# A change to a kernel

A Trainium2 kernel in raw Bass. Each change is traced through the code before it is run; then its result is given, and at the end why.

## The inputs

From the reference program:

~~~python
kernel_name = 'mk_prb_d1_jaxref_r8_0ee447'
~~~

The reference program's inputs, by name, type and shape:

~~~text
L0_attn_hidden_states: float32 [8, 256, 512]
L0_attn_Wq: float32 [4096, 512]
L0_attn_bq: float32 [4096]
L0_attn_Wk: float32 [1024, 512]
L0_attn_bk: float32 [1024]
L0_attn_Wv: float32 [1024, 512]
L0_attn_bv: float32 [1024]
L0_attn_Wo: float32 [512, 4096]
L0_attn_M: float32 [8, 128, 128]
L0_attn_z: float32 [8, 128]
L0_ffn_w: int8 [512, 512]
L0_ffn_w_scale: float32 [512, 512]
L0_ffn_b: float32 [512]
~~~

## The kernel

This version passes the check below.

~~~python
from contextlib import ExitStack
import concourse.bass as bass
from concourse import mybir
F32 = mybir.dt.float32
F32R = mybir.dt.float32r
BF16 = mybir.dt.bfloat16
I8 = mybir.dt.int8
I32 = mybir.dt.int32
ALU = mybir.AluOpType
ACT = mybir.ActivationFunctionType
AX = mybir.AxisListType
LN_EPS = 1e-5
DEN_EPS = 1e-6
def retrieval_and_dense(nc, x_d, xT_d, WqT_d, bq_d, WoT_d, MT_d, z_d, w_d, wscale_d, b_d, out_d):
    P = 128
    T, _, HID = x_d.shape
    G, D = z_d.shape
    R, K, _, E = WqT_d.shape
    HALF = E // 2
    GH = G // 2
    SLOTS = 6
    FIRST_ALIASED = T - 2 * (SLOTS - 1)
    LEAD = 5
    SRING = 5
    XRING = 4
    POOL_HEADS = (0, 2, 4, 6)
    DVE_HEADS = (1, 3, 5, 7)
    assert P == D and HID == 512 and HALF == 512 and R == 4 and T == 16 and G == 8 and K == 4
    with ExitStack() as ctx:
        def sb(name, shape, dt=F32):
            return ctx.enter_context(nc.sbuf_tensor(name, shape, dt))
        def bank(name):
            return ctx.enter_context(nc.psum_tensor(name, [P, 512], F32))
        def sem(name):
            return ctx.enter_context(nc.semaphore(name))
        x = sb("x", [P, T, HID])
        stage_own = sb("stage_own", [P, 2 * HID])
        xT = sb("xT", [P, XRING, K, P])
        xT_hi = sb("xT_hi", [P, 2, K, P], F32R)
        xT_lo = sb("xT_lo", [P, 2, K, P], F32R)
        WqT_hi = sb("WqT_hi", [P, K, E], F32R)
        WqT_lo = sb("WqT_lo", [P, K, E], F32R)
        wd_hi = sb("wd_hi", [P, K, HID], F32R)
        wd_lo = sb("wd_lo", [P, K, HID], F32R)
        P_hi = sb("P_hi", [P, G, HID], F32R)
        P_lo = sb("P_lo", [P, G, HID], F32R)
        Wo_sum = sb("Wo_sum", [P, 2, HID])
        MT = sb("MT", [P, G, D])
        bq_b = sb("bq_b", [P, E])
        z_b = sb("z_b", [P, E])
        b_b = sb("b_b", [P, HID])
        sbuf_s = sb("s", [P, SRING, E])
        ebuf = sb("ebuf", [P, 2, E])
        aT_hi = sb("aT_hi", [P, 2, G, P], F32R)
        aT_lo = sb("aT_lo", [P, 2, G, P], F32R)
        wd_raw = sb("wd_raw", [P, K, HID])
        w_words = sb("w_words", [P, K, HID // 4], I32)
        mean_b = sb("mean_b", [P, 2, P])
        ident = sb("ident", [P, P])
        neg_half = sb("neg_half", [P, 1])
        stats = sb("stats", [P, 2, 6])
        meanvar = sb("meanvar", [P, T, 2])
        vareps = sb("vareps", [P, T])
        rstd = sb("rstd", [P, T])
        den = sb("den", [P, G])
        den_e = sb("den_e", [P, G])
        rden = sb("rden", [P, 2, G])
        warm_b = sb("warm_b", [P, HID], BF16)
        warm_r = P_hi[:, 0, :]
        w_i8 = w_words[:].bitcast(I8)
        WqT_raw = sbuf_s[:, 0:K, :]
        w_f32 = ebuf[:].rearrange("p r (a n) -> p (r a) n", n=HID)
        def stage(n):
            s = n % SLOTS
            if s == SLOTS - 1:
                return stage_own[:]
            t = FIRST_ALIASED + 2 * s
            return x[:, t:t + 2, :].rearrange("p t c -> p (t c)")
        q_ps = [bank("q0_ps"), bank("q1_ps")]
        dense_ps = bank("dense_ps")
        aT_ps = [bank("aT0_ps"), bank("aT1_ps")]
        attn_ps = [bank("attn0_ps"), bank("attn1_ps")]
        mean_ps = bank("mean_ps")
        def q_bank(t, h):
            return attn_ps[h] if t == 1 else q_ps[h]
        def last_attn_ps(c):
            return [attn_ps[(T - 1) % 2], q_ps[0]][c][:, 0:HID // 2]
        x_in = [sem(f"x_in{t}") for t in range(T)]
        xT_in = [sem(f"xT_in{t}") for t in range(T)]
        wq_in = [sem(f"wq_in{k}") for k in range(K)]
        stage_in = [sem(f"stage_in{s}") for s in range(SLOTS)]
        w_in, wscale_in, bq_in, z_in, b_in, M_in = (
            sem(n) for n in ("w_in", "wscale_in", "bq_in", "z_in", "b_in", "M_in"))
        warm_set = sem("warm_set")
        consts_set = sem("consts_set")
        stats_set = sem("stats_set")
        meanvar_ready = sem("meanvar_ready")
        vareps_ready = sem("vareps_ready")
        rstd_ready = sem("rstd_ready")
        mean_filled = sem("mean_filled")
        mean_copied = sem("mean_copied")
        xc_by_dve = sem("xc_by_dve")
        xc_by_pool = sem("xc_by_pool")
        xT_hi_ready = sem("xT_hi_ready")
        xT_lo_ready = sem("xT_lo_ready")
        wq_hi_ready = sem("wq_hi_ready")
        wq_lo_by_dve = sem("wq_lo_by_dve")
        wq_lo_by_pool = sem("wq_lo_by_pool")
        w_cast = sem("w_cast")
        wd_by_pool = sem("wd_by_pool")
        wd_by_dve = sem("wd_by_dve")
        wd_hi_ready = sem("wd_hi_ready")
        wd_lo_ready = sem("wd_lo_ready")
        pool_pairs = sem("pool_pairs")
        pool_summed = sem("pool_summed")
        dve_pairs = sem("dve_pairs")
        dve_summed = sem("dve_summed")
        P_filled = sem("P_filled")
        P_hi_ready = sem("P_hi_ready")
        P_lo_ready = sem("P_lo_ready")
        q_filled = sem("q_filled")
        q_biased = sem("q_biased")
        qneg_ready = sem("qneg_ready")
        exp_ready = sem("exp_ready")
        s_ready = sem("s_ready")
        sz_ready = sem("sz_ready")
        den_ready = sem("den_ready")
        den_e_ready = sem("den_e_ready")
        rden_ready = sem("rden_ready")
        a_ready = sem("a_ready")
        b_added = sem("b_added")
        dense_filled = sem("dense_filled")
        dense_added = sem("dense_added")
        aT_filled = sem("aT_filled")
        aT_hi_ready = sem("aT_hi_ready")
        aT_lo_ready = sem("aT_lo_ready")
        attn_filled = sem("attn_filled")
        attn_added = sem("attn_added")
        stored = sem("stored")
        block = ctx.enter_context(nc.Block())
        def wait_pairs(eng, g):
            if g in POOL_HEADS:
                eng.wait_ge(pool_pairs, POOL_HEADS.index(g) + 1)
            else:
                eng.wait_ge(dve_pairs, DVE_HEADS.index(g) + 1)
        def wait_summed(eng, g):
            if g in POOL_HEADS:
                eng.wait_ge(pool_summed, POOL_HEADS.index(g) + 1)
            else:
                eng.wait_ge(dve_summed, DVE_HEADS.index(g) + 1)
        def halves(h):
            return slice(h * HALF, (h + 1) * HALF)
        @block.sync
        def _(sp):
            def load_x(t):
                sp.dma_start(x[:, t, :], x_d[t]).then_inc(x_in[t], 16)
            def load_xT(t):
                if t >= XRING:
                    sp.wait_ge(xT_lo_ready, t - XRING + 1)
                sp.dma_start(xT[:, t % XRING, :, :].rearrange("p k r -> p (k r)"), xT_d[t]).then_inc(xT_in[t], 16)
            def load_wq(k):
                sp.dma_start(WqT_raw[:, k, :], WqT_d[0, k]).then_inc(wq_in[k], 16)
            def load_wo(n):
                g, j = n // 2, n % 2
                if n >= SLOTS:
                    old = (n - SLOTS) // 2
                    if n % 2 == 1:
                        wait_pairs(sp, old)
                    else:
                        wait_summed(sp, old)
                sp.dma_start(stage(n), WoT_d[g][:, j * 2 * HID:(j + 1) * 2 * HID]).then_inc(stage_in[n % SLOTS], 16)
            load_x(0)
            load_xT(0)
            load_wq(0)
            load_x(1)
            load_xT(1)
            for k in range(1, K):
                load_wq(k)
            sp.dma_start(w_words[:], w_d).then_inc(w_in, 16)
            sp.dma_start(wd_raw[:], wscale_d).then_inc(wscale_in, 16)
            sp.dma_start(bq_b[:], bq_d.unsqueeze(0).to_broadcast([P, E])).then_inc(bq_in, 16)
            load_x(2)
            load_xT(2)
            sp.dma_start(MT[:], MT_d).then_inc(M_in, 16)
            sp.dma_start(z_b[:].rearrange("p (g d) -> p g d", g=G),
                         z_d.unsqueeze(0).to_broadcast([P, G, D])).then_inc(z_in, 16)
            load_wo(0)
            load_wo(1)
            sp.dma_start(b_b[:], b_d.unsqueeze(0).to_broadcast([P, HID])).then_inc(b_in, 16)
            load_x(3)
            load_xT(3)
            for n in range(2, 6):
                load_wo(n)
            load_x(4)
            load_xT(4)
            for n in range(6, 12):
                load_wo(n)
            load_x(5)
            load_xT(5)
            for n in range(12, 16):
                load_wo(n)
            for t in range(6, T):
                n = max(n for n in range(2 * G) if n % SLOTS == (t - FIRST_ALIASED) // 2)
                if n % 2 == 1:
                    wait_pairs(sp, n // 2)
                else:
                    wait_summed(sp, n // 2)
                load_x(t)
                load_xT(t)
                if t >= 10:
                    sp.wait_ge(attn_added, t - 9)
                    sp.dma_start(out_d[t - 10], x[:, t - 10, :]).then_inc(stored, 16)
            for t in range(T - 10, T - 1):
                sp.wait_ge(attn_added, t + 1)
                sp.dma_start(out_d[t], x[:, t, :]).then_inc(stored, 16)
            for c in range(2):
                cols = slice(c * HID // 2, (c + 1) * HID // 2)
                sp.wait_ge(attn_added, T + c)
                sp.dma_start(out_d[T - 1][:, cols], x[:, T - 1, cols]).then_inc(stored, 16)
            sp.wait_ge(stored, 16 * (T + 1))
        @block.gpsimd
        def _(pool):
            def rstd_of(t):
                pool.wait_ge(vareps_ready, t + 1)
                nc.gpsimd.tensor_tensor(rstd[:, t:t + 1], vareps[:, t:t + 1], neg_half[:], ALU.pow
                                        ).then_inc(rstd_ready, 1)
            def center(t):
                pool.wait_ge(mean_copied, t - 1)
                pool.wait_ge(xT_in[t], 16)
                nc.gpsimd.tensor_tensor(xT[:, t % XRING, :, :], xT[:, t % XRING, :, :],
                                        mean_b[:, t % 2, :].unsqueeze(1).to_broadcast([P, K, P]), ALU.subtract
                                        ).then_inc(xc_by_pool, 1)
            def split_wq_lo(k):
                pool.wait_ge(wq_hi_ready, k + 2)
                nc.gpsimd.tensor_tensor(WqT_lo[:, k, :], WqT_raw[:, k, :], WqT_hi[:, k, :].bitcast(F32), ALU.subtract
                                        ).then_inc(wq_lo_by_pool, 1)
            def scale_w():
                pool.wait_ge(wscale_in, 16)
                pool.wait_ge(w_cast, 1)
                nc.gpsimd.tensor_tensor(wd_raw[:, :K // 2, :], w_f32[:, :K // 2, :], wd_raw[:, :K // 2, :], ALU.mult
                                        ).then_inc(wd_by_pool, 1)
            def sum_wo(g):
                i = POOL_HEADS.index(g)
                first, second = stage(2 * g), stage(2 * g + 1)
                pool.wait_ge(stage_in[2 * g % SLOTS], 16 * (2 * g // SLOTS + 1))
                pool.wait_ge(stage_in[(2 * g + 1) % SLOTS], 16 * ((2 * g + 1) // SLOTS + 1))
                nc.gpsimd.tensor_tensor(first, first, second, ALU.add).then_inc(pool_pairs, 1)
                pool.wait_ge(pool_pairs, i + 1)
                if g >= 2:
                    pool.wait_ge(P_filled, g - 1)
                nc.gpsimd.tensor_tensor(Wo_sum[:, g % 2, :], first[:, :HID], first[:, HID:], ALU.add
                                        ).then_inc(pool_summed, 1)
            def times_z(t, h):
                if t == 0 and h == 0:
                    pool.wait_ge(z_in, 16)
                pool.wait_ge(s_ready, 2 * t + h + 1)
                nc.gpsimd.tensor_tensor(ebuf[:, t % 2, halves(h)], sbuf_s[:, t % SRING, halves(h)],
                                        z_b[:, halves(h)], ALU.mult).then_inc(sz_ready, 1)
            def add_b(t):
                if t == 0:
                    pool.wait_ge(b_in, 16)
                pool.wait_ge(dense_added, t + 1)
                nc.gpsimd.tensor_tensor(x[:, t, :], x[:, t, :], b_b[:], ALU.add).then_inc(b_added, 1)
            nc.gpsimd.memset(neg_half[:], -0.5).then_inc(consts_set, 1)
            nc.gpsimd.memset(ident[:], 0.0).then_inc(consts_set, 1)
            pool.wait_ge(consts_set, 2)
            nc.gpsimd.affine_select(out=ident[:], in_=ident[:], compare_op=ALU.not_equal, fill=1.0,
                                    base=0, pattern=[[-1, P]], channel_multiplier=1).then_inc(consts_set, 1)
            split_wq_lo(1)
            rstd_of(0)
            rstd_of(1)
            split_wq_lo(3)
            scale_w()
            center(2)
            rstd_of(2)
            sum_wo(0)
            times_z(0, 0)
            times_z(0, 1)
            add_b(0)
            center(3)
            sum_wo(2)
            times_z(1, 0)
            times_z(1, 1)
            add_b(1)
            rstd_of(3)
            center(4)
            times_z(2, 0)
            sum_wo(4)
            times_z(2, 1)
            add_b(2)
            rstd_of(4)
            sum_wo(6)
            times_z(3, 0)
            times_z(3, 1)
            add_b(3)
            rstd_of(5)
            center(5)
            times_z(4, 0)
            times_z(4, 1)
            add_b(4)
            for t in range(LEAD, T):
                if t + 1 < T:
                    rstd_of(t + 1)
                    center(t + 1)
                times_z(t, 0)
                times_z(t, 1)
                add_b(t)
        @block.scalar
        def _(act):
            def copy_mean(t):
                act.wait_ge(mean_filled, t + 1)
                if t >= 4:
                    act.wait_ge(xc_by_pool, t - 3)
                nc.scalar.activation(mean_b[:, t % 2, :], mean_ps[:, 0:P], ACT.Copy
                                     ).then_inc(mean_copied, 1)
            def copy_xT_hi(t):
                if t < 2:
                    act.wait_ge(xc_by_dve, t + 1)
                else:
                    act.wait_ge(xc_by_pool, t - 1)
                    act.wait_ge(dense_filled, t - 1)
                nc.scalar.activation(xT_hi[:, t % 2, :, :], xT[:, t % XRING, :, :], ACT.Copy
                                     ).then_inc(xT_hi_ready, 1)
            def copy_wq_hi(k, cols):
                act.wait_ge(wq_in[k], 16)
                nc.scalar.activation(WqT_hi[:, k, cols], WqT_raw[:, k, cols], ACT.Copy).then_inc(wq_hi_ready, 1)
            def cast_w():
                act.wait_ge(w_in, 16)
                for j in range(2):
                    ks = slice(j * K // 2, (j + 1) * K // 2)
                    nc.scalar.activation(w_f32[:, ks, :], w_i8[:, ks, :], ACT.Copy).then_inc(w_cast, 1)
            def copy_wd_hi():
                for j in range(2):
                    ks = slice(j * K // 2, (j + 1) * K // 2)
                    act.wait_ge([wd_by_pool, wd_by_dve][j], 1)
                    nc.scalar.activation(wd_hi[:, ks, :], wd_raw[:, ks, :], ACT.Copy).then_inc(wd_hi_ready, 1)
            def exp_of(t, h):
                act.wait_ge(q_biased, 2 * t + h + 1)
                if t < 2:
                    act.wait_ge([wd_by_pool, wd_by_dve][t], 1)
                else:
                    act.wait_ge(den_ready, t - 1)
                e = ebuf[:, t % 2, halves(h)]
                nc.scalar.activation(e, sbuf_s[:, t % SRING, halves(h)], ACT.Relu, scale=-1.0).then_inc(qneg_ready, 1)
                act.wait_ge(qneg_ready, 2 * t + h + 1)
                nc.scalar.activation(e, e, ACT.Exp, scale=-1.0).then_inc(exp_ready, 1)
            def copy_P_hi(g):
                act.wait_ge(P_filled, g + 1)
                nc.scalar.activation(P_hi[:, g, :], attn_ps[g % 2][:], ACT.Copy).then_inc(P_hi_ready, 1)
            def make_a(t):
                act.wait_ge(rden_ready, t + 1)
                act.wait_ge(sz_ready, 2 * t + 2)
                for g in range(G):
                    a_g = sbuf_s[:, t % SRING, g * D:(g + 1) * D]
                    last = nc.scalar.activation(a_g, a_g, ACT.Copy, scale=rden[:, t % 2, g:g + 1])
                last.then_inc(a_ready, 1)
            def copy_aT_hi(t):
                for h in range(2):
                    act.wait_ge(aT_filled, 2 * t + h + 1)
                    if t >= 2:
                        act.wait_ge(attn_filled, t - 1)
                    nc.scalar.activation(aT_hi[:, t % 2, h * GH:(h + 1) * GH, :].rearrange("p g r -> p (g r)"),
                                         aT_ps[h][:], ACT.Copy).then_inc(aT_hi_ready, 1)
            copy_wq_hi(0, halves(0))
            copy_xT_hi(0)
            copy_wq_hi(0, halves(1))
            copy_xT_hi(1)
            for k in range(1, K):
                copy_wq_hi(k, slice(0, E))
            cast_w()
            copy_mean(2)
            copy_wd_hi()
            exp_of(0, 0)
            exp_of(0, 1)
            exp_of(1, 0)
            exp_of(1, 1)
            copy_xT_hi(2)
            make_a(0)
            copy_mean(3)
            copy_P_hi(0)
            copy_xT_hi(3)
            exp_of(2, 0)
            copy_P_hi(1)
            make_a(1)
            exp_of(2, 1)
            copy_P_hi(2)
            copy_mean(4)
            exp_of(3, 0)
            copy_P_hi(3)
            exp_of(3, 1)
            make_a(2)
            copy_xT_hi(4)
            copy_P_hi(4)
            exp_of(4, 0)
            copy_P_hi(5)
            copy_mean(5)
            exp_of(4, 1)
            make_a(3)
            copy_xT_hi(5)
            copy_aT_hi(0)
            copy_P_hi(6)
            copy_P_hi(7)
            copy_aT_hi(1)
            for t in range(LEAD, T):
                if t > LEAD:
                    copy_aT_hi(t - 4)
                if t + 1 < T:
                    copy_mean(t + 1)
                exp_of(t, 0)
                if t + 1 < T:
                    copy_xT_hi(t + 1)
                exp_of(t, 1)
                make_a(t - 1)
            make_a(T - 1)
            for t in range(T - 4, T):
                copy_aT_hi(t)
        @block.vector
        def _(dve):
            def statistics(t):
                dve.wait_ge(x_in[t], 16)
                if t >= 2:
                    dve.wait_ge(meanvar_ready, t - 1)
                nc.vector.bn_stats(stats[:, t % 2, :], x[:, t, :]).then_inc(stats_set, 1)
            def mean_and_variance(t):
                dve.wait_ge(stats_set, t + 1)
                nc.vector.bn_aggr(meanvar[:, t, :], stats[:, t % 2, :]).then_inc(meanvar_ready, 1)
            def variance_eps(t):
                dve.wait_ge(meanvar_ready, t + 1)
                nc.vector.tensor_scalar_add(vareps[:, t:t + 1], meanvar[:, t, 1:2], LN_EPS).then_inc(vareps_ready, 1)
            def moments(t):
                statistics(t)
                mean_and_variance(t)
                variance_eps(t)
            def center(t):
                dve.wait_ge(mean_filled, t + 1)
                dve.wait_ge(xT_in[t], 16)
                nc.vector.tensor_tensor(xT[:, t % XRING, :, :], xT[:, t % XRING, :, :],
                                        mean_ps[:, 0:P].unsqueeze(1).to_broadcast([P, K, P]),
                                        ALU.subtract).then_inc(xc_by_dve, 1)
            def split_xT_lo(t):
                dve.wait_ge(xT_hi_ready, t + 1)
                if t >= 2:
                    dve.wait_ge(dense_filled, t - 1)
                nc.vector.tensor_tensor(xT_lo[:, t % 2, :, :], xT[:, t % XRING, :, :],
                                        xT_hi[:, t % 2, :, :].bitcast(F32), ALU.subtract).then_inc(xT_lo_ready, 1)
            def split_wq_lo(k, cols, hi_by):
                dve.wait_ge(wq_hi_ready, hi_by)
                nc.vector.tensor_tensor(WqT_lo[:, k, cols], WqT_raw[:, k, cols], WqT_hi[:, k, cols].bitcast(F32),
                                        ALU.subtract).then_inc(wq_lo_by_dve, 1)
            def scale_w():
                dve.wait_ge(wscale_in, 16)
                dve.wait_ge(w_cast, 2)
                nc.vector.tensor_tensor(wd_raw[:, K // 2:, :], w_f32[:, K // 2:, :], wd_raw[:, K // 2:, :], ALU.mult
                                        ).then_inc(wd_by_dve, 1)
            def split_wd_lo(j):
                ks = slice(j * K // 2, (j + 1) * K // 2)
                dve.wait_ge(wd_hi_ready, j + 1)
                nc.vector.tensor_tensor(wd_lo[:, ks, :], wd_raw[:, ks, :], wd_hi[:, ks, :].bitcast(F32), ALU.subtract
                                        ).then_inc(wd_lo_ready, 1)
            def sum_wo(g):
                i = DVE_HEADS.index(g)
                first, second = stage(2 * g), stage(2 * g + 1)
                dve.wait_ge(stage_in[2 * g % SLOTS], 16 * (2 * g // SLOTS + 1))
                dve.wait_ge(stage_in[(2 * g + 1) % SLOTS], 16 * ((2 * g + 1) // SLOTS + 1))
                nc.vector.tensor_tensor(first, first, second, ALU.add).then_inc(dve_pairs, 1)
                dve.wait_ge(dve_pairs, i + 1)
                if g >= 2:
                    dve.wait_ge(P_filled, g - 1)
                nc.vector.tensor_tensor(Wo_sum[:, g % 2, :], first[:, :HID], first[:, HID:], ALU.add
                                        ).then_inc(dve_summed, 1)
            def split_P_lo(g):
                dve.wait_ge(P_hi_ready, g + 1)
                nc.vector.tensor_tensor(P_lo[:, g, :], attn_ps[g % 2][:], P_hi[:, g, :].bitcast(F32), ALU.subtract
                                        ).then_inc(P_lo_ready, 1)
            def add_bias(t, h):
                if t == 0 and h == 0:
                    dve.wait_ge(bq_in, 16)
                if h == 0:
                    dve.wait_ge(rstd_ready, t + 1)
                    if t >= SRING:
                        dve.wait_ge(aT_filled, 2 * (t - SRING) + 2)
                dve.wait_ge(q_filled, 2 * t + h + 1)
                nc.vector.scalar_tensor_tensor(sbuf_s[:, t % SRING, halves(h)], q_bank(t, h)[:], rstd[:, t:t + 1],
                                               bq_b[:, halves(h)], ALU.mult, ALU.add).then_inc(q_biased, 1)
            def make_s(t, h):
                s = sbuf_s[:, t % SRING, halves(h)]
                dve.wait_ge(exp_ready, 2 * t + h + 1)
                nc.vector.scalar_tensor_tensor(s, s, 0.0, ebuf[:, t % 2, halves(h)], ALU.max, ALU.add
                                               ).then_inc(s_ready, 1)
            def denominator(t):
                dve.wait_ge(sz_ready, 2 * t + 2)
                nc.vector.reduce_sum(den[:], ebuf[:, t % 2, :].rearrange("p (g d) -> p g d", g=G), AX.X
                                     ).then_inc(den_ready, 1)
                dve.wait_ge(den_ready, t + 1)
                nc.vector.tensor_scalar_add(den_e[:], den[:], DEN_EPS).then_inc(den_e_ready, 1)
                dve.wait_ge(den_e_ready, t + 1)
                if t >= 2:
                    dve.wait_ge(a_ready, t - 1)
                nc.vector.reciprocal(rden[:, t % 2, :], den_e[:]).then_inc(rden_ready, 1)
            def add_dense(t):
                dve.wait_ge(dense_filled, t + 1)
                nc.vector.scalar_tensor_tensor(x[:, t, :], dense_ps[:], rstd[:, t:t + 1], x[:, t, :],
                                               ALU.mult, ALU.add).then_inc(dense_added, 1)
            def split_aT_lo(t):
                for h in range(2):
                    dve.wait_ge(aT_hi_ready, 2 * t + h + 1)
                    if t >= 2:
                        dve.wait_ge(attn_filled, t - 1)
                    gs = slice(h * GH, (h + 1) * GH)
                    nc.vector.tensor_tensor(aT_lo[:, t % 2, gs, :].rearrange("p g r -> p (g r)"), aT_ps[h][:],
                                            aT_hi[:, t % 2, gs, :].rearrange("p g r -> p (g r)").bitcast(F32),
                                            ALU.subtract).then_inc(aT_lo_ready, 1)
            def add_attn(t):
                dve.wait_ge(attn_filled, t + 1)
                dve.wait_ge(b_added, t + 1)
                nc.vector.tensor_tensor(x[:, t, :], attn_ps[t % 2][:], x[:, t, :], ALU.add).then_inc(attn_added, 1)
            nc.vector.memset(warm_r.bitcast(F32), 0.0).then_inc(warm_set, 1)
            nc.vector.memset(warm_b[:], 0.0).then_inc(warm_set, 1)
            moments(0)
            center(0)
            split_wq_lo(0, halves(0), 1)
            split_xT_lo(0)
            split_wq_lo(0, halves(1), 2)
            moments(1)
            center(1)
            split_xT_lo(1)
            split_wq_lo(2, slice(0, E), 4)
            moments(2)
            scale_w()
            split_wd_lo(0)
            split_wd_lo(1)
            add_bias(0, 0)
            add_bias(0, 1)
            add_bias(1, 0)
            make_s(0, 0)
            add_bias(1, 1)
            make_s(0, 1)
            split_xT_lo(2)
            add_dense(0)
            moments(3)
            denominator(0)
            make_s(1, 0)
            make_s(1, 1)
            sum_wo(1)
            add_dense(1)
            split_P_lo(0)
            denominator(1)
            split_xT_lo(3)
            add_bias(2, 0)
            split_P_lo(1)
            add_bias(2, 1)
            sum_wo(3)
            moments(4)
            make_s(2, 0)
            split_P_lo(2)
            make_s(2, 1)
            add_dense(2)
            add_bias(3, 0)
            split_P_lo(3)
            denominator(2)
            add_bias(3, 1)
            make_s(3, 0)
            sum_wo(5)
            make_s(3, 1)
            split_xT_lo(4)
            moments(5)
            add_dense(3)
            split_P_lo(4)
            denominator(3)
            add_bias(4, 0)
            sum_wo(7)
            split_P_lo(5)
            add_bias(4, 1)
            make_s(4, 0)
            make_s(4, 1)
            split_xT_lo(5)
            add_dense(4)
            split_aT_lo(0)
            split_P_lo(6)
            split_P_lo(7)
            split_aT_lo(1)
            denominator(4)
            for t in range(LEAD, T):
                if t > LEAD:
                    split_aT_lo(t - 4)
                add_bias(t, 0)
                if t + 1 < T:
                    moments(t + 1)
                add_bias(t, 1)
                make_s(t, 0)
                make_s(t, 1)
                if t + 1 < T:
                    split_xT_lo(t + 1)
                add_dense(t)
                denominator(t)
                add_attn(t - LEAD)
            split_aT_lo(T - 4)
            for t in range(T - LEAD, T - 1):
                add_attn(t)
                if t + 2 < T:
                    split_aT_lo(t + 2)
            for c in range(2):
                cols = slice(c * HID // 2, (c + 1) * HID // 2)
                dve.wait_ge(attn_filled, T + c)
                dve.wait_ge(b_added, T)
                nc.vector.tensor_tensor(x[:, T - 1, cols], last_attn_ps(c), x[:, T - 1, cols], ALU.add
                                        ).then_inc(attn_added, 1)
        @block.tensor
        def _(pe):
            def three_passes(out, x_hi, x_lo, w_hi, w_lo, start, stop):
                nc.tensor.matmul(out, x_hi, w_hi, start=start, stop=False)
                nc.tensor.matmul(out, x_hi, w_lo, start=False, stop=False)
                return nc.tensor.matmul(out, x_lo, w_hi, start=False, stop=stop)
            def spread_mean(t):
                pe.wait_ge(meanvar_ready, t + 1)
                if 1 <= t <= 2:
                    pe.wait_ge(xc_by_dve, t)
                elif t >= 3:
                    pe.wait_ge(mean_copied, t - 2)
                nc.tensor.transpose(mean_ps[:, 0:P], meanvar[:, t, 0:1].to_broadcast([P, P]), ident[:]).then_inc(mean_filled, 1)
            def q_chunk(t, h, k):
                return three_passes(q_bank(t, h)[:], xT_hi[:, t % 2, k, :], xT_lo[:, t % 2, k, :],
                                    WqT_hi[:, k, halves(h)], WqT_lo[:, k, halves(h)], k == 0, k == K - 1)
            def product_q(t, h):
                pe.wait_ge(xT_lo_ready, t + 1)
                pe.wait_ge(q_biased, h + 1 if t == 2 else 2 * t - 1 + h)
                for k in range(K):
                    last = q_chunk(t, h, k)
                last.then_inc(q_filled, 1)
            def product_dense(t):
                if t >= 1:
                    pe.wait_ge(dense_added, t)
                for k in range(K):
                    if t == 0:
                        pe.wait_ge(wd_lo_ready, 2 * k // K + 1)
                    last = three_passes(dense_ps[:], xT_hi[:, t % 2, k, :], xT_lo[:, t % 2, k, :],
                                        wd_hi[:, k, :], wd_lo[:, k, :], k == 0, k == K - 1)
                last.then_inc(dense_filled, 1)
            def product_P(g):
                if g == 0:
                    pe.wait_ge(M_in, 16)
                wait_summed(pe, g)
                if g < 2:
                    pe.wait_ge(q_biased, 3 + g)
                else:
                    pe.wait_ge(P_lo_ready, g - 1)
                nc.tensor.matmul(attn_ps[g % 2][:], MT[:, g, :], Wo_sum[:, g % 2, :], start=True, stop=True
                                 ).then_inc(P_filled, 1)
            def transpose_a(t):
                pe.wait_ge(a_ready, t + 1)
                for h in range(2):
                    if t >= 1:
                        pe.wait_ge(aT_lo_ready, 2 * t - 1 + h)
                    for i in range(GH):
                        g = h * GH + i
                        last = nc.tensor.transpose(aT_ps[h][:, i * P:(i + 1) * P],
                                                   sbuf_s[:, t % SRING, g * D:(g + 1) * D], ident[:])
                    last.then_inc(aT_filled, 1)
            def product_attn(t):
                pe.wait_ge(P_lo_ready, G)
                if t >= 2:
                    pe.wait_ge(attn_added, t - 1)
                for g in range(G):
                    if g % GH == 0:
                        pe.wait_ge(aT_lo_ready, 2 * t + g // GH + 1)
                    last = three_passes(attn_ps[t % 2][:], aT_hi[:, t % 2, g, :], aT_lo[:, t % 2, g, :],
                                        P_hi[:, g, :], P_lo[:, g, :], g == 0, g == G - 1)
                last.then_inc(attn_filled, 1)
            pe.wait_ge(warm_set, 2)
            for i in range(3):
                nc.tensor.matmul(dense_ps[:], warm_r[:, 0:P], warm_r, start=True, stop=True)
            for i in range(4):
                nc.tensor.matmul(aT_ps[i % 2][:], warm_r[:, 0:P], warm_r, start=True, stop=True)
            for i in range(4):
                nc.tensor.matmul(dense_ps[:], warm_b[:, 0:P], warm_b[:], start=True, stop=True)
            pe.wait_ge(consts_set, 3)
            spread_mean(0)
            for k in range(K):
                for t in range(2):
                    if k == 0 and t == 1:
                        spread_mean(1)
                    if k == 0:
                        pe.wait_ge(xT_lo_ready, t + 1)
                    for h in range(2):
                        if t == 0:
                            if k == 0:
                                pe.wait_ge(wq_lo_by_dve, h + 1)
                            elif k == 2:
                                pe.wait_ge(wq_lo_by_dve, 3)
                            else:
                                pe.wait_ge(wq_lo_by_pool, (k + 1) // 2)
                        last = q_chunk(t, h, k)
                        if k == K - 1:
                            last.then_inc(q_filled, 1)
            spread_mean(2)
            product_dense(0)
            product_dense(1)
            spread_mean(3)
            product_q(2, 0)
            product_P(0)
            product_q(2, 1)
            product_P(1)
            product_dense(2)
            product_P(2)
            spread_mean(4)
            product_q(3, 0)
            product_P(3)
            product_q(3, 1)
            product_dense(3)
            product_P(4)
            spread_mean(5)
            product_q(4, 0)
            product_P(5)
            product_q(4, 1)
            transpose_a(0)
            product_dense(4)
            product_P(6)
            product_P(7)
            transpose_a(1)
            for t in range(LEAD, T):
                product_q(t, 0)
                if t + 1 < T:
                    spread_mean(t + 1)
                product_q(t, 1)
                product_dense(t)
                product_attn(t - LEAD)
                transpose_a(t - 3)
            for t in range(T - LEAD, T - 1):
                product_attn(t)
                if t + 2 < T:
                    transpose_a(t + 2)
            for c in range(2):
                cols = slice(c * HID // 2, (c + 1) * HID // 2)
                for g in range(G):
                    if c == 0 and g % GH == 0:
                        pe.wait_ge(aT_lo_ready, 2 * (T - 1) + g // GH + 1)
                    if c == 0 and g == 0:
                        pe.wait_ge(attn_added, T - 2)
                    last = three_passes(last_attn_ps(c), aT_hi[:, (T - 1) % 2, g, :], aT_lo[:, (T - 1) % 2, g, :],
                                        P_hi[:, g, cols], P_lo[:, g, cols], g == 0, g == G - 1)
                last.then_inc(attn_filled, 1)
def kernel(**inputs):
    import numpy as np
    import concourse.bacc as bacc
    from concourse.bass_utils import run_bass_kernel_spmd
    x = np.asarray(inputs["L0_attn_hidden_states"])
    tiles = x.reshape(16, 128, 512)
    laid_out = {
        "x": tiles,
        "xT": tiles.reshape(16, 128, 4, 128).transpose(0, 3, 2, 1).reshape(16, 128, 512),
        "WqT": np.asarray(inputs["L0_attn_Wq"]).reshape(8, 4, 128, 4, 128).transpose(1, 3, 4, 0, 2).reshape(
            4, 4, 128, 1024),
        "bq": np.asarray(inputs["L0_attn_bq"]).reshape(8, 4, 128)[:, 0].reshape(1024),
        "WoT": np.asarray(inputs["L0_attn_Wo"]).reshape(512, 8, 4, 128).transpose(1, 3, 2, 0).reshape(8, 128, 2048),
        "MT": np.asarray(inputs["L0_attn_M"]).transpose(2, 0, 1),
        "z": np.asarray(inputs["L0_attn_z"]),
        "w": np.ascontiguousarray(np.asarray(inputs["L0_ffn_w"]).reshape(4, 128, 512).transpose(1, 0, 2)).view(np.int32),
        "w_scale": np.asarray(inputs["L0_ffn_w_scale"]).reshape(4, 128, 512).transpose(1, 0, 2),
        "b": np.asarray(inputs["L0_ffn_b"]),
    }
    nc = bacc.Bacc("TRN2", target_bir_lowering=False, num_devices=1)
    arrays, args = {}, []
    for name, v in laid_out.items():
        v = np.ascontiguousarray(v)
        arrays[f"in_{name}"] = v
        args.append(nc.dram_tensor(f"in_{name}", v.shape, mybir.dt.from_np(v.dtype), kind="ExternalInput").ap())
    out = nc.dram_tensor("out", (16, 128, 512), F32, kind="ExternalOutput").ap()
    retrieval_and_dense(nc, *args, out)
    result = run_bass_kernel_spmd(nc, [arrays], core_ids=[0])
    return result.results[0]["out"].reshape(x.shape)
~~~

## The check

Each version is built for the chip and then run in the instruction-level simulator with its race detector on. The run must end, and the outputs must be finite and agree with the reference within bounds. A version can fail by a data race, a semaphore race, a deadlock, NaN or inf, wrong values, a read of memory that it has not written, or a refusal by the build. The simulator fills memory that was never written with NaN and refuses most reads of bytes that still belong to an earlier tile. The race detector takes semaphore waits and drains, with what follows from them, as order. Queue order serves between TensorE's matmuls and transposes, except in the row-tile case below; on another engine it does not order a compute instruction's write after an earlier compute instruction's read, whatever the distance. It also counts as data races, when nothing orders them, two engines on one PSUM bank and 32-partition quadrant, reads included; two matmuls from different row tiles of one tiling mode into one bank and quadrant; and two Pool instructions in which different Q7 cores both read or both write the same 16 partitions, the cores being counted from each operand's start partition. A wait on an engine's compute instruction covers its earlier compute instructions. Most reads of SBUF or PSUM bytes last written under another tensor's name are refused, padding included.

## Change 1, to the kernel above

~~~diff
--- before.py
+++ after.py
@@ -11,7 +11,7 @@
 AX = mybir.AxisListType
 LN_EPS = 1e-5
 DEN_EPS = 1e-6
-def retrieval_and_dense(nc, x_d, xT_d, WqT_d, bq_d, WoT_d, MT_d, z_d, w_d, wscale_d, b_d, out_d):
+def retrieval_and_dense(nc, x_d, WqT_d, bq_d, WoT_d, MT_d, z_d, w_d, wscale_d, b_d, out_d):
     P = 128
     T, _, HID = x_d.shape
     G, D = z_d.shape
@@ -22,7 +22,6 @@
     FIRST_ALIASED = T - 2 * (SLOTS - 1)
     LEAD = 5
     SRING = 5
-    XRING = 4
     POOL_HEADS = (0, 2, 4, 6)
     DVE_HEADS = (1, 3, 5, 7)
     assert P == D and HID == 512 and HALF == 512 and R == 4 and T == 16 and G == 8 and K == 4
@@ -35,7 +34,7 @@
             return ctx.enter_context(nc.semaphore(name))
         x = sb("x", [P, T, HID])
         stage_own = sb("stage_own", [P, 2 * HID])
-        xT = sb("xT", [P, XRING, K, P])
+        xn = sb("xn", [P, 2, HID])
         xT_hi = sb("xT_hi", [P, 2, K, P], F32R)
         xT_lo = sb("xT_lo", [P, 2, K, P], F32R)
         WqT_hi = sb("WqT_hi", [P, K, E], F32R)
@@ -55,7 +54,6 @@
         aT_lo = sb("aT_lo", [P, 2, G, P], F32R)
         wd_raw = sb("wd_raw", [P, K, HID])
         w_words = sb("w_words", [P, K, HID // 4], I32)
-        mean_b = sb("mean_b", [P, 2, P])
         ident = sb("ident", [P, P])
         neg_half = sb("neg_half", [P, 1])
         stats = sb("stats", [P, 2, 6])
@@ -80,13 +78,12 @@
         dense_ps = bank("dense_ps")
         aT_ps = [bank("aT0_ps"), bank("aT1_ps")]
         attn_ps = [bank("attn0_ps"), bank("attn1_ps")]
-        mean_ps = bank("mean_ps")
+        xT_ps = bank("xT_ps")
         def q_bank(t, h):
             return attn_ps[h] if t == 1 else q_ps[h]
         def last_attn_ps(c):
             return [attn_ps[(T - 1) % 2], q_ps[0]][c][:, 0:HID // 2]
         x_in = [sem(f"x_in{t}") for t in range(T)]
-        xT_in = [sem(f"xT_in{t}") for t in range(T)]
         wq_in = [sem(f"wq_in{k}") for k in range(K)]
         stage_in = [sem(f"stage_in{s}") for s in range(SLOTS)]
         w_in, wscale_in, bq_in, z_in, b_in, M_in = (
@@ -97,10 +94,8 @@
         meanvar_ready = sem("meanvar_ready")
         vareps_ready = sem("vareps_ready")
         rstd_ready = sem("rstd_ready")
-        mean_filled = sem("mean_filled")
-        mean_copied = sem("mean_copied")
-        xc_by_dve = sem("xc_by_dve")
-        xc_by_pool = sem("xc_by_pool")
+        xn_ready = sem("xn_ready")
+        xT_filled = sem("xT_filled")
         xT_hi_ready = sem("xT_hi_ready")
         xT_lo_ready = sem("xT_lo_ready")
         wq_hi_ready = sem("wq_hi_ready")
@@ -154,10 +149,6 @@
         def _(sp):
             def load_x(t):
                 sp.dma_start(x[:, t, :], x_d[t]).then_inc(x_in[t], 16)
-            def load_xT(t):
-                if t >= XRING:
-                    sp.wait_ge(xT_lo_ready, t - XRING + 1)
-                sp.dma_start(xT[:, t % XRING, :, :].rearrange("p k r -> p (k r)"), xT_d[t]).then_inc(xT_in[t], 16)
             def load_wq(k):
                 sp.dma_start(WqT_raw[:, k, :], WqT_d[0, k]).then_inc(wq_in[k], 16)
             def load_wo(n):
@@ -170,17 +161,14 @@
                         wait_summed(sp, old)
                 sp.dma_start(stage(n), WoT_d[g][:, j * 2 * HID:(j + 1) * 2 * HID]).then_inc(stage_in[n % SLOTS], 16)
             load_x(0)
-            load_xT(0)
             load_wq(0)
             load_x(1)
-            load_xT(1)
             for k in range(1, K):
                 load_wq(k)
             sp.dma_start(w_words[:], w_d).then_inc(w_in, 16)
             sp.dma_start(wd_raw[:], wscale_d).then_inc(wscale_in, 16)
             sp.dma_start(bq_b[:], bq_d.unsqueeze(0).to_broadcast([P, E])).then_inc(bq_in, 16)
             load_x(2)
-            load_xT(2)
             sp.dma_start(MT[:], MT_d).then_inc(M_in, 16)
             sp.dma_start(z_b[:].rearrange("p (g d) -> p g d", g=G),
                          z_d.unsqueeze(0).to_broadcast([P, G, D])).then_inc(z_in, 16)
@@ -188,15 +176,12 @@
             load_wo(1)
             sp.dma_start(b_b[:], b_d.unsqueeze(0).to_broadcast([P, HID])).then_inc(b_in, 16)
             load_x(3)
-            load_xT(3)
             for n in range(2, 6):
                 load_wo(n)
             load_x(4)
-            load_xT(4)
             for n in range(6, 12):
                 load_wo(n)
             load_x(5)
-            load_xT(5)
             for n in range(12, 16):
                 load_wo(n)
             for t in range(6, T):
@@ -206,7 +191,6 @@
                 else:
                     wait_summed(sp, n // 2)
                 load_x(t)
-                load_xT(t)
                 if t >= 10:
                     sp.wait_ge(attn_added, t - 9)
                     sp.dma_start(out_d[t - 10], x[:, t - 10, :]).then_inc(stored, 16)
@@ -224,12 +208,6 @@
                 pool.wait_ge(vareps_ready, t + 1)
                 nc.gpsimd.tensor_tensor(rstd[:, t:t + 1], vareps[:, t:t + 1], neg_half[:], ALU.pow
                                         ).then_inc(rstd_ready, 1)
-            def center(t):
-                pool.wait_ge(mean_copied, t - 1)
-                pool.wait_ge(xT_in[t], 16)
-                nc.gpsimd.tensor_tensor(xT[:, t % XRING, :, :], xT[:, t % XRING, :, :],
-                                        mean_b[:, t % 2, :].unsqueeze(1).to_broadcast([P, K, P]), ALU.subtract
-                                        ).then_inc(xc_by_pool, 1)
             def split_wq_lo(k):
                 pool.wait_ge(wq_hi_ready, k + 2)
                 nc.gpsimd.tensor_tensor(WqT_lo[:, k, :], WqT_raw[:, k, :], WqT_hi[:, k, :].bitcast(F32), ALU.subtract
@@ -266,24 +244,21 @@
             pool.wait_ge(consts_set, 2)
             nc.gpsimd.affine_select(out=ident[:], in_=ident[:], compare_op=ALU.not_equal, fill=1.0,
                                     base=0, pattern=[[-1, P]], channel_multiplier=1).then_inc(consts_set, 1)
-            split_wq_lo(1)
             rstd_of(0)
             rstd_of(1)
+            split_wq_lo(1)
+            rstd_of(2)
             split_wq_lo(3)
             scale_w()
-            center(2)
-            rstd_of(2)
             sum_wo(0)
             times_z(0, 0)
             times_z(0, 1)
             add_b(0)
-            center(3)
             sum_wo(2)
             times_z(1, 0)
             times_z(1, 1)
             add_b(1)
             rstd_of(3)
-            center(4)
             times_z(2, 0)
             sum_wo(4)
             times_z(2, 1)
@@ -294,32 +269,22 @@
             times_z(3, 1)
             add_b(3)
             rstd_of(5)
-            center(5)
             times_z(4, 0)
             times_z(4, 1)
             add_b(4)
             for t in range(LEAD, T):
                 if t + 1 < T:
                     rstd_of(t + 1)
-                    center(t + 1)
                 times_z(t, 0)
                 times_z(t, 1)
                 add_b(t)
         @block.scalar
         def _(act):
-            def copy_mean(t):
-                act.wait_ge(mean_filled, t + 1)
-                if t >= 4:
-                    act.wait_ge(xc_by_pool, t - 3)
-                nc.scalar.activation(mean_b[:, t % 2, :], mean_ps[:, 0:P], ACT.Copy
-                                     ).then_inc(mean_copied, 1)
             def copy_xT_hi(t):
-                if t < 2:
-                    act.wait_ge(xc_by_dve, t + 1)
-                else:
-                    act.wait_ge(xc_by_pool, t - 1)
+                act.wait_ge(xT_filled, t + 1)
+                if t >= 2:
                     act.wait_ge(dense_filled, t - 1)
-                nc.scalar.activation(xT_hi[:, t % 2, :, :], xT[:, t % XRING, :, :], ACT.Copy
+                nc.scalar.activation(xT_hi[:, t % 2, :, :].rearrange("p k r -> p (k r)"), xT_ps[:], ACT.Copy
                                      ).then_inc(xT_hi_ready, 1)
             def copy_wq_hi(k, cols):
                 act.wait_ge(wq_in[k], 16)
@@ -368,7 +333,6 @@
             for k in range(1, K):
                 copy_wq_hi(k, slice(0, E))
             cast_w()
-            copy_mean(2)
             copy_wd_hi()
             exp_of(0, 0)
             exp_of(0, 1)
@@ -376,7 +340,6 @@
             exp_of(1, 1)
             copy_xT_hi(2)
             make_a(0)
-            copy_mean(3)
             copy_P_hi(0)
             copy_xT_hi(3)
             exp_of(2, 0)
@@ -384,7 +347,6 @@
             make_a(1)
             exp_of(2, 1)
             copy_P_hi(2)
-            copy_mean(4)
             exp_of(3, 0)
             copy_P_hi(3)
             exp_of(3, 1)
@@ -393,7 +355,6 @@
             copy_P_hi(4)
             exp_of(4, 0)
             copy_P_hi(5)
-            copy_mean(5)
             exp_of(4, 1)
             make_a(3)
             copy_xT_hi(5)
@@ -404,8 +365,6 @@
             for t in range(LEAD, T):
                 if t > LEAD:
                     copy_aT_hi(t - 4)
-                if t + 1 < T:
-                    copy_mean(t + 1)
                 exp_of(t, 0)
                 if t + 1 < T:
                     copy_xT_hi(t + 1)
@@ -431,18 +390,19 @@
                 statistics(t)
                 mean_and_variance(t)
                 variance_eps(t)
-            def center(t):
-                dve.wait_ge(mean_filled, t + 1)
-                dve.wait_ge(xT_in[t], 16)
-                nc.vector.tensor_tensor(xT[:, t % XRING, :, :], xT[:, t % XRING, :, :],
-                                        mean_ps[:, 0:P].unsqueeze(1).to_broadcast([P, K, P]),
-                                        ALU.subtract).then_inc(xc_by_dve, 1)
+            def normalise(t):
+                dve.wait_ge(rstd_ready, t + 1)
+                if t >= 2:
+                    dve.wait_ge(xT_filled, t - 1)
+                nc.vector.tensor_scalar(xn[:, t % 2, :], x[:, t, :], meanvar[:, t, 0:1], rstd[:, t:t + 1],
+                                        ALU.subtract, ALU.mult).then_inc(xn_ready, 1)
             def split_xT_lo(t):
                 dve.wait_ge(xT_hi_ready, t + 1)
                 if t >= 2:
                     dve.wait_ge(dense_filled, t - 1)
-                nc.vector.tensor_tensor(xT_lo[:, t % 2, :, :], xT[:, t % XRING, :, :],
-                                        xT_hi[:, t % 2, :, :].bitcast(F32), ALU.subtract).then_inc(xT_lo_ready, 1)
+                nc.vector.tensor_tensor(xT_lo[:, t % 2, :, :].rearrange("p k r -> p (k r)"), xT_ps[:],
+                                        xT_hi[:, t % 2, :, :].rearrange("p k r -> p (k r)").bitcast(F32),
+                                        ALU.subtract).then_inc(xT_lo_ready, 1)
             def split_wq_lo(k, cols, hi_by):
                 dve.wait_ge(wq_hi_ready, hi_by)
                 nc.vector.tensor_tensor(WqT_lo[:, k, cols], WqT_raw[:, k, cols], WqT_hi[:, k, cols].bitcast(F32),
@@ -475,13 +435,11 @@
             def add_bias(t, h):
                 if t == 0 and h == 0:
                     dve.wait_ge(bq_in, 16)
-                if h == 0:
-                    dve.wait_ge(rstd_ready, t + 1)
-                    if t >= SRING:
-                        dve.wait_ge(aT_filled, 2 * (t - SRING) + 2)
+                if h == 0 and t >= SRING:
+                    dve.wait_ge(aT_filled, 2 * (t - SRING) + 2)
                 dve.wait_ge(q_filled, 2 * t + h + 1)
-                nc.vector.scalar_tensor_tensor(sbuf_s[:, t % SRING, halves(h)], q_bank(t, h)[:], rstd[:, t:t + 1],
-                                               bq_b[:, halves(h)], ALU.mult, ALU.add).then_inc(q_biased, 1)
+                nc.vector.tensor_tensor(sbuf_s[:, t % SRING, halves(h)], q_bank(t, h)[:], bq_b[:, halves(h)], ALU.add
+                                        ).then_inc(q_biased, 1)
             def make_s(t, h):
                 s = sbuf_s[:, t % SRING, halves(h)]
                 dve.wait_ge(exp_ready, 2 * t + h + 1)
@@ -499,8 +457,7 @@
                 nc.vector.reciprocal(rden[:, t % 2, :], den_e[:]).then_inc(rden_ready, 1)
             def add_dense(t):
                 dve.wait_ge(dense_filled, t + 1)
-                nc.vector.scalar_tensor_tensor(x[:, t, :], dense_ps[:], rstd[:, t:t + 1], x[:, t, :],
-                                               ALU.mult, ALU.add).then_inc(dense_added, 1)
+                nc.vector.tensor_tensor(x[:, t, :], dense_ps[:], x[:, t, :], ALU.add).then_inc(dense_added, 1)
             def split_aT_lo(t):
                 for h in range(2):
                     dve.wait_ge(aT_hi_ready, 2 * t + h + 1)
@@ -517,15 +474,16 @@
             nc.vector.memset(warm_r.bitcast(F32), 0.0).then_inc(warm_set, 1)
             nc.vector.memset(warm_b[:], 0.0).then_inc(warm_set, 1)
             moments(0)
-            center(0)
+            normalise(0)
             split_wq_lo(0, halves(0), 1)
             split_xT_lo(0)
             split_wq_lo(0, halves(1), 2)
             moments(1)
-            center(1)
+            normalise(1)
             split_xT_lo(1)
             split_wq_lo(2, slice(0, E), 4)
             moments(2)
+            normalise(2)
             scale_w()
             split_wd_lo(0)
             split_wd_lo(1)
@@ -538,6 +496,7 @@
             split_xT_lo(2)
             add_dense(0)
             moments(3)
+            normalise(3)
             denominator(0)
             make_s(1, 0)
             make_s(1, 1)
@@ -551,6 +510,7 @@
             add_bias(2, 1)
             sum_wo(3)
             moments(4)
+            normalise(4)
             make_s(2, 0)
             split_P_lo(2)
             make_s(2, 1)
@@ -564,6 +524,7 @@
             make_s(3, 1)
             split_xT_lo(4)
             moments(5)
+            normalise(5)
             add_dense(3)
             split_P_lo(4)
             denominator(3)
@@ -586,6 +547,7 @@
                 add_bias(t, 0)
                 if t + 1 < T:
                     moments(t + 1)
+                    normalise(t + 1)
                 add_bias(t, 1)
                 make_s(t, 0)
                 make_s(t, 1)
@@ -611,13 +573,13 @@
                 nc.tensor.matmul(out, x_hi, w_hi, start=start, stop=False)
                 nc.tensor.matmul(out, x_hi, w_lo, start=False, stop=False)
                 return nc.tensor.matmul(out, x_lo, w_hi, start=False, stop=stop)
-            def spread_mean(t):
-                pe.wait_ge(meanvar_ready, t + 1)
-                if 1 <= t <= 2:
-                    pe.wait_ge(xc_by_dve, t)
-                elif t >= 3:
-                    pe.wait_ge(mean_copied, t - 2)
-                nc.tensor.transpose(mean_ps[:, 0:P], meanvar[:, t, 0:1].to_broadcast([P, P]), ident[:]).then_inc(mean_filled, 1)
+            def transpose_x(t):
+                pe.wait_ge(xn_ready, t + 1)
+                if t >= 1:
+                    pe.wait_ge(xT_lo_ready, t)
+                for k in range(K):
+                    last = nc.tensor.transpose(xT_ps[:, k * P:(k + 1) * P], xn[:, t % 2, k * P:(k + 1) * P], ident[:])
+                last.then_inc(xT_filled, 1)
             def q_chunk(t, h, k):
                 return three_passes(q_bank(t, h)[:], xT_hi[:, t % 2, k, :], xT_lo[:, t % 2, k, :],
                                     WqT_hi[:, k, halves(h)], WqT_lo[:, k, halves(h)], k == 0, k == K - 1)
@@ -674,11 +636,11 @@
             for i in range(4):
                 nc.tensor.matmul(dense_ps[:], warm_b[:, 0:P], warm_b[:], start=True, stop=True)
             pe.wait_ge(consts_set, 3)
-            spread_mean(0)
+            transpose_x(0)
             for k in range(K):
                 for t in range(2):
                     if k == 0 and t == 1:
-                        spread_mean(1)
+                        transpose_x(1)
                     if k == 0:
                         pe.wait_ge(xT_lo_ready, t + 1)
                     for h in range(2):
@@ -692,23 +654,23 @@
                         last = q_chunk(t, h, k)
                         if k == K - 1:
                             last.then_inc(q_filled, 1)
-            spread_mean(2)
+            transpose_x(2)
             product_dense(0)
             product_dense(1)
-            spread_mean(3)
+            transpose_x(3)
             product_q(2, 0)
             product_P(0)
             product_q(2, 1)
             product_P(1)
             product_dense(2)
             product_P(2)
-            spread_mean(4)
+            transpose_x(4)
             product_q(3, 0)
             product_P(3)
             product_q(3, 1)
             product_dense(3)
             product_P(4)
-            spread_mean(5)
+            transpose_x(5)
             product_q(4, 0)
             product_P(5)
             product_q(4, 1)
@@ -720,7 +682,7 @@
             for t in range(LEAD, T):
                 product_q(t, 0)
                 if t + 1 < T:
-                    spread_mean(t + 1)
+                    transpose_x(t + 1)
                 product_q(t, 1)
                 product_dense(t)
                 product_attn(t - LEAD)
@@ -747,7 +709,6 @@
     tiles = x.reshape(16, 128, 512)
     laid_out = {
         "x": tiles,
-        "xT": tiles.reshape(16, 128, 4, 128).transpose(0, 3, 2, 1).reshape(16, 128, 512),
         "WqT": np.asarray(inputs["L0_attn_Wq"]).reshape(8, 4, 128, 4, 128).transpose(1, 3, 4, 0, 2).reshape(
             4, 4, 128, 1024),
         "bq": np.asarray(inputs["L0_attn_bq"]).reshape(8, 4, 128)[:, 0].reshape(1024),
~~~

### Trace

1. The hunks in order.
- Signature: `xT_d` goes. `XRING` goes.
- SBUF: `xT` (4·4·128·4 = 8192 B per partition) and `mean_b` (1024 B) go; `xn` `[P, 2, HID]` (4096 B) arrives.
- PSUM: `mean_ps` becomes `xT_ps`, still eight banks.
- Semaphores: `xT_in`, `mean_filled`, `mean_copied`, `xc_by_dve` and `xc_by_pool` go; `xn_ready` and `xT_filled` arrive.
- SP: `load_xT` and its calls go.
- Pool: `center` goes. `rstd_of(0)`, `rstd_of(1)` move ahead of `split_wq_lo(1)`, and `rstd_of(2)` moves ahead of `split_wq_lo(3)`. `rstd_of(3)` to `rstd_of(5)` keep their places.
- Act: `copy_mean` goes; `copy_xT_hi` reads `xT_ps` after `xT_filled`.
- DVE: `center` becomes `normalise`, called after each `moments`; `split_xT_lo` reads `xT_ps`; `add_bias` and `add_dense` lose the `rstd` factor.
- PE: `spread_mean` becomes `transpose_x`, four transposes into `xT_ps`.
- Host: the "xT" entry goes.

2. Host and signature. The remaining order is x, WqT, bq, WoT, MT, z, w, w_scale, b, then out, which matches `x_d, WqT_d, bq_d, WoT_d, MT_d, z_d, w_d, wscale_d, b_d, out_d`. No printed line still uses `xT_d`, `XRING` or `mean_b`. SBUF use shrinks by 5120 B. This closes.

3. Operands of the new instructions. `normalise` is a Vector `tensor_scalar` with two `[P, 1]` scalars, `meanvar[:, t, 0:1]` and `rstd[:, t:t + 1]`, both fp32. The Trainium skill's page on DVE scalar operands asks that two pointer scalars share a dtype, and they do. `transpose_x` writes fp32 columns 0:512 of one bank, 2048 B, from 128x128 blocks of `xn` with the fp32 `ident`. `split_xT_lo` has one PSUM tensor input (`xT_ps`) and one SBUF input. These are legal.

4. Is `xT_ps` free of bank conflicts? PE fills it, with `last.then_inc(xT_filled, 1)`. Act reads after `xT_filled >= t+1`. DVE reads after `xT_hi_ready >= t+1`, so after Act. PE rewrites after `pe.wait_ge(xT_lo_ready, t)`, so after the DVE read of t-1. The three engines take turns; this closes.

5. Is `xn` guarded? The write at t=2 reuses slot 0 and waits `xT_filled >= 1`, which is transpose 0. At t=15, slot 1, it waits 14, which is transposes 0 to 13. PE reads after `xn_ready >= t+1`. The reads of `x[:, t, :]` by `normalise(t)` precede the write by `add_dense(t)`, and the chain `xn_ready`, `xT_filled`, `xT_hi_ready`, `xT_lo_ready`, `dense_filled` orders the two through waits. `meanvar` was waited on in `variance_eps`. This closes too.

6. First trips by hand. Pool sets `ident` and does `rstd_of(0)` after `vareps_ready >= 1`. DVE `normalise(0)` passes on `rstd_ready >= 1`, giving `xn_ready` 1. PE transposes, `xT_filled` 1. Act has done `copy_wq_hi(0, halves(0))` and does `copy_xT_hi(0)`. DVE does `split_wq_lo(0, halves(0), 1)`, `split_xT_lo(0)` and `split_wq_lo(0, halves(1), 2)`. PE runs the k=0 chunks of tile 0. DVE `moments(1)`, Pool `rstd_of(1)`, DVE `normalise(1)`, PE `transpose_x(1)` with `xT_lo_ready >= 1`. Act then does `copy_xT_hi(1)` and `copy_wq_hi(1)`, raising `wq_hi_ready` to 3.

7. Could Pool's `split_wq_lo(1)`, waiting `wq_hi_ready >= 3`, block `rstd_of(2)` in a cycle with `normalise(2)`? Step 6 reaches 3 with only tiles 0 and 1. DVE `split_wq_lo(2, slice(0, E), 4)` needs 4, from `copy_wq_hi(2)`, which needs only a load. `moments(2)` then sets `vareps_ready` 3, Pool does `rstd_of(2)`, `rstd_ready` is 3, and `normalise(2)` needs 3. No cycle here.

8. On to tile 3. Pool continues with `split_wq_lo(3)`, `scale_w()`, `sum_wo(0)`, `times_z(0, 0)`, `times_z(0, 1)`, `add_b(0)`, `sum_wo(2)`, `times_z(1, 0)`, `times_z(1, 1)`, `add_b(1)`, and only then `rstd_of(3)`. DVE runs `make_s(0, 0)`, `add_bias(1, 1)`, `make_s(0, 1)`, `split_xT_lo(2)`, `add_dense(0)`, `moments(3)`, `normalise(3)`, `denominator(0)`, `make_s(1, 0)`. What lets `normalise(3)` go?

9. `normalise(3)` executes `dve.wait_ge(rstd_ready, t + 1)`, that is 4. The only increment of `rstd_ready` is in `rstd_of`, and calls 0, 1, 2 give 3. The fourth is `rstd_of(3)`. Before it on Pool, `times_z(1, 0)` executes `pool.wait_ge(s_ready, 2 * t + h + 1)` = 3. `s_ready` is raised only by `make_s`. The calls ahead of `normalise(3)` are `make_s(0, 0)` and `make_s(0, 1)`, so it stands at 2. The third is `make_s(1, 0)`, behind `normalise(3)` on the same DVE stream.

10. Is there an escape? Each engine's stream takes its waits in program order, so DVE cannot pass its wait on 4 and Pool cannot pass its wait on 3. No third engine raises either semaphore. Even past it, `add_b(1)` waits `dense_added >= 2`, and `add_dense(1)` is also behind `normalise(3)`. The cycle holds on every schedule. Before the change the first DVE wait on `rstd_ready >= 4` was in `add_bias(3, 0)`, far behind `make_s(1, 1)` and `add_dense(1)`, so the old place of `rstd_of(3)` was fine.

11. Does DVE reach `normalise(3)` without another fault? `split_xT_lo(2)` needs `copy_xT_hi(2)`, which needs `xT_filled >= 3` and `dense_filled >= 1`. `transpose_x(2)` has `xn_ready` 3 and `xT_lo_ready` 2, and `product_dense(0)` follows it. `add_bias(0, 0)` overwrites `WqT_raw` bytes in the ring: `q_filled >= 1` comes after PE waited `wq_lo_by_pool` 2 and `wq_lo_by_dve` 3, so every split reader has finished and through them the Act copies. Dropping its rstd wait loses nothing, since `rstd` is no longer read there.

12. Remaining places. `add_dense(0)` adds `dense_ps`, whose left operand is now scaled by rstd already, so the arithmetic agrees. In the steady loop, Pool calls `rstd_of(t + 1)` before `times_z(t, 0)`, and DVE calls `normalise(t + 1)` after `moments(t + 1)`; no cycle there. Tile 4 has a like hazard: `normalise(4)` needs 5, while `rstd_of(4)` follows `times_z(2, 0)`, which needs `make_s(2, 0)` behind `normalise(4)`. It is never reached.

13. Weighing. The buffers, banks and operands close, and no race is found on the path before tile 3. The certain fault is the cycle of steps 9 and 10 between DVE at `normalise(3)` and Pool at `times_z(1, 0)`. The forecast is that the run stops there, with nothing stored.

Verdict before the run: it deadlocks (chance of passing: 2 in 100).

### Result

The version deadlocked.

~~~text
DeadlockException: Deadlock detected!
simulate(): machine quiescent with 11 timeline(s) still parked — deadlock:
  Core 0: DVE waits for PL, PL waits for PE, PE waits for DVE.
  Core 0: DVE is stuck at I-883 (EventSemaphore, just before kernel.py:397): rstd_ready (Sem137) is 3 and must be >= 4. PL I-196 (TensorTensor, kernel.py:209) would add 1, but comes 4 instructions after I-188, where PL is stuck; 12 more instructions would add to it.
  Core 0: PL is stuck at I-188 (TensorTensor, kernel.py:229): P_filled (Sem154) is 0 and must be >= 1. PE I-1635 (Matmult, kernel.py:609) would add 1, but comes 19 instructions after I-1613, where PE is stuck; 7 more instructions would add to it.
  Core 0: PE is stuck at I-1613 (EventSemaphore, just before kernel.py:581): xn_ready (Sem138) is 3 and must be >= 4. DVE I-884 (TensorScalarPtr, kernel.py:397) would add 1, but comes 1 instruction after I-883, where DVE is stuck; 12 more instructions would add to it.
  Core 0: ACT is stuck at I-364 (EventSemaphore, just before kernel.py:320): rden_ready (Sem165
~~~

## Trying a fix

Step 9 found DVE's wait: `rstd_ready` is 3, needs 4. The message places Pool earlier, in `sum_wo(2)`: its second add needs `P_filled` 1. `product_P(0)` would supply it, but follows `transpose_x(3)`, where PE needs `xn_ready` 4 from `normalise(3)`. The added `normalise(3)` made `rstd_of(3)` urgent. The last line is cut after `rden_ready`. A repair must run `rstd_of(3)` before `sum_wo(2)`; after `add_b(0)` works, since `moments(3)` needs nothing later from Pool. The slip recurs: `normalise(4)` precedes `make_s(2, 0)`, which `times_z(2, 0)` needs before `rstd_of(4)`, and `normalise(5)` precedes `add_dense(3)`, which `add_b(3)` needs before `rstd_of(5)`. These move behind `add_b(1)` and `add_b(2)`.

~~~diff
--- before.py
+++ after.py
@@ -255,19 +255,19 @@
             times_z(0, 1)
             add_b(0)
+            rstd_of(3)
             sum_wo(2)
             times_z(1, 0)
             times_z(1, 1)
             add_b(1)
-            rstd_of(3)
+            rstd_of(4)
             times_z(2, 0)
             sum_wo(4)
             times_z(2, 1)
             add_b(2)
-            rstd_of(4)
+            rstd_of(5)
             sum_wo(6)
             times_z(3, 0)
             times_z(3, 1)
             add_b(3)
-            rstd_of(5)
             times_z(4, 0)
             times_z(4, 1)
~~~

Each moved call now follows only Pool work that DVE can feed before the matching `normalise`: `moments(4)` needs `times_z(1, 1)` through `denominator(1)`, and `moments(5)` needs `times_z(2, 1)` through `denominator(2)`, both ahead on Pool. The order of the `rstd_ready` increments stays 0 to 15, and no space changes. The risk is a fault in later tiles that the deadlock hid; the loop's waits, recounted for tiles 5 and 6, close. A pass is expected. Chance of passing: 90 in 100.

The patched version passed the check.

The run confirms that the three moves together pass; it was not made on a chip, and no move was tested alone. The "must" of the try is too strong: with the other streams as they are, `rstd_of(3)` need only stand ahead of the wait on `P_filled` inside `sum_wo(2)` (not run). DVE is also not the only feeder: `sum_wo(2)` and `sum_wo(4)` need `product_P(0)` and `product_P(2)` from PE, which stand ahead of `transpose_x(4)`. The patch cures the cycle and keeps the whole change. It gives up some freedom on Pool: `sum_wo(2)`, `times_z(2, 0)` and `sum_wo(6)` now stand behind waits for `vareps_ready` 4, 5 and 6, where they stood behind 3, 4 and 5. By the code, `rstd_of(5)` could also stand directly before `add_b(3)`, leaving `sum_wo(6)` ahead of it.

## Why change 1 failed

The rule, from the code and the message, is that each stream takes its waits in program order, so a producer must not stand behind a wait that only work after its consumer can satisfy. In the passing kernel `spread_mean(3)` needed no rstd, so PE could go on to `product_P(0)` while `rstd_of(3)` was still outstanding. A chip would hang too, as the cycle is made of real semaphore waits; the Trainium skill's page on debugging hangs names unsatisfiable waits as a cause.

The trace in hindsight. Steps 8 and 9 decided it: `normalise(3)` needs a fourth `rstd_ready` that Pool issues too late. The place of the stop was wrong. Step 13, "the run stops there", is false for Pool: it stops earlier, in `sum_wo(2)`, and PE is a third member of the reported cycle. The cycle of steps 9 and 10 is in the code, but Pool never reaches its wait on 3 in the run. The `times_z(1, 0)` cycle would follow if `sum_wo(2)` were passed (not run).

The tile 4 hazard of step 12 is real by the code (not run); the patched version lacks it. The trace missed the tile 5 one, `rstd_of(5)` behind `add_b(3)`, which the patched version also removes.

To carry over. When a change moves the first consumer of a value earlier on one engine, or its producer later, walk the producer's stream back from that value's increment and check every wait in front of it, those hidden inside helpers such as `sum_wo` included, against what the other engines issue only after the consumer. Repeat this for each hand-placed tile.
